# A change to a kernel

A Trainium2 kernel in raw Bass. Each change is traced through the code before it is run; then its result is given, and at the end why.

## The inputs

From the reference program:

~~~python
kernel_name = 'mk_macaron_d2_jaxref_r8_bc55f7'
~~~

The reference program's inputs, by name, type and shape:

~~~text
L0_attn_x: float32 [8, 512, 128]
L0_attn_Wq: float32 [1024, 128]
L0_attn_Wk: float32 [1024, 128]
L0_attn_Wv: float32 [1024, 128]
L0_attn_Wo: float32 [128, 1024]
L0_attn_bo: float32 [128]
L0_ffn_w_gate: float32 [352, 128]
L0_ffn_w_up: float32 [352, 128]
L0_ffn_w_down: float32 [128, 352]
L1_attn_w_qkv: float32 [6, 128, 384]
L1_attn_w_out: float32 [6, 128, 128]
L1_attn_b_out: float32 [6, 128]
L1_attn_gamma: float32 [6, 128]
L1_attn_beta: float32 [6, 128]
L1_ffn_Wg: float32 [8, 128]
L1_ffn_W1: float32 [8, 256, 128]
L1_ffn_W2: float32 [8, 256, 128]
L1_ffn_W3: float32 [8, 128, 256]
~~~

## The kernel

This version passes the check below. Parts that the changes do not touch are left out, as marked.

~~~python
from contextlib import ExitStack
import concourse.bass as bass
from concourse import mybir
F32 = mybir.dt.float32
I32 = mybir.dt.int32
F16 = mybir.dt.float16
BF16 = mybir.dt.bfloat16
ALU = mybir.AluOpType
ACT = mybir.ActivationFunctionType
AX = mybir.AxisListType
ds = bass.ds
P = 128
NB = 8
TPB = 4
SEQ = TPB * P
NT = NB * TPB
HEADS, DH = 16, 64
# ... lines 18 to 21 left out
BLK = 16
E = 8
EH = 256
DEPTH = 6
REGION = NT * P + P
NTILES = 2 * NT + 8
DUMP = NTILES * P
ROW = 144
LN_EPS = 1e-5
SM_EPS = 1e-10
W_ATTN = 64.0
# ... lines 33 to 39 left out
    def __init__(self, eng, sem, base=0):
        self.eng, self.sem, self.base, self.n = eng, sem, base, 0
    def link(self, ins):
        self.n += 1
        ins.then_inc(self.sem, 1)
        self.eng.wait_ge(self.sem, self.base + self.n)
LN_LINKS = 15
FP4_LINKS = 8
def ln_stats(nc, ch, src, w, summed=False):
# ... lines 49 to 54 left out
    var, y, s, mean, gap = (w[x][:, 0:n] for x in ("var", "rstd", "tmp", "mean", "gap"))
    v.tensor_tensor(mean, even[:, :, 1], odd[:, :, 1], ALU.add)
    v.tensor_tensor(gap, even[:, :, 1], odd[:, :, 1], ALU.subtract)
    ch.link(v.scalar_tensor_tensor(out=s, in0=even[:, :, 2], scalar=P * LN_EPS, in1=odd[:, :, 2], op0=ALU.add, op1=ALU.add))
    v.tensor_scalar(mean, mean, 0.5, None, ALU.mult)
    ch.link(v.scalar_tensor_tensor(out=gap, in0=gap, scalar=0.25, in1=gap, op0=ALU.mult, op1=ALU.mult))
    ch.link(v.scalar_tensor_tensor(out=var, in0=s, scalar=1.0 / P, in1=gap, op0=ALU.mult, op1=ALU.add))
# ... lines 62 to 64 left out
        ch.link(v.scalar_tensor_tensor(out=s, in0=s, scalar=-0.5, in1=var, op0=ALU.mult, op1=ALU.mult))
        ch.link(v.scalar_tensor_tensor(out=y, in0=s, scalar=1.5, in1=y, op0=ALU.add, op1=ALU.mult))
def ln_rstd_on_pool(nc, ch, w):
    p = nc.gpsimd
    even, odd = w["stats"][:, :, 0:3], w["stats"][:, :, 3:6]
    var, y, s, mean, gap = (w[x][:] for x in ("var", "rstd", "tmp", "mean", "gap"))
# ... lines 71 to 83 left out
        last = p.tensor_tensor(y, y, s, ALU.mult)
        ch.link(last)
def ln_apply(nc, src, dst, w, first=0):
    for t in range(src.shape[1]):
        c = slice(first + t, first + t + 1)
        last = nc.vector.tensor_scalar(dst[:, t, :], src[:, t, :], w["mean"][:, c], w["rstd"][:, c], ALU.subtract, ALU.mult)
    return last
def layer_norm(nc, ch, src, dst, w, summed=False):
    ln_stats(nc, ch, src, w, summed)
    ch.link(ln_apply(nc, src, dst, w))
def fp4_grid(nc, ch, src, q, scale, w):
# ... lines 95 to 99 left out
    wide = lambda a: a.unsqueeze(2).to_broadcast([P, nb, BLK])
    ch.link(nc.vector.tensor_reduce(amax, blk(src), AX.X, ALU.max, apply_absolute_value=True))
# ... lines 102 to 120 left out
    ch.link(nc.vector.scalar_tensor_tensor(out=ratio, in0=square, scalar=FLOOR, in1=ratio, op0=ALU.add, op1=ALU.add))
# ... lines 122 to 126 left out
def ln_scratch(sb, tag, n=TPB):
    return {"stats": sb(f"{tag}_stats", [P, n, 6]), **{x: sb(f"{tag}_{x}", [P, n]) for x in ("mean", "gap", "var", "rstd", "tmp")}}
GATE_BATCHES = 2
GATE_TILES = GATE_BATCHES * TPB
GATE_CHUNKS = NT // GATE_TILES
def gate_store(s, split_weights):
    wide = [P, GATE_TILES, E]
    store = {n: s.sb(f"gate_{n}", wide) for n in ("rest", "key", "is1", "is2", "at1", "at2", "place")}
    store.update({n: s.sb(f"gate_{n}", [P, GATE_TILES]) for n in ("v1", "v2", "k1", "ex", "p1", "shift")})
    store["chosen"] = [s.sb(f"gate_chosen{i}", wide, F16) for i in range(2)]
    store["xTb"] = [split_weights[:, i, :] for i in range(2)]
    store["logits"] = s.sb("gate_logits", [P, NT, E])
    store["before"], store["here"] = s.sb("gate_before", [P, GATE_CHUNKS + 1, E], F16), s.sb("gate_here", [P, E])
# ... lines 140 to 145 stand in the diff
    return slice(c * GATE_TILES, (c + 1) * GATE_TILES)
def gate_constants(nc, pool, gate, rows, first, last):
    p = nc.gpsimd
    p.memset(gate["earlier"][:], 1.0)
    p.memset(gate["ones"][:], 1.0)
    p.memset(gate["before"][:, 0, :], 0.0)
    for k in range(2):
        p.memset(rows[k][:, :, P:ROW], 0.0)
# ... lines 154 to 157 left out
                    pattern=[[1, P]], channel_multiplier=-1)
# ... lines 159 to 167 stand in the diff
    ch.link(nc.gpsimd.tensor_tensor(gate["shift"][:], w["mean"][:], w["rstd"][:], ALU.mult))
# ... lines 169 to 177 stand in the diff
    return last
def gate_logits(nc, mem, out, b):
    for t in range(TPB):
        last = nc.tensor.matmul(out[:, t * E:(t + 1) * E], mem["gate"]["xTb"][b % 2][:, t * P:(t + 1) * P], mem["wgT"][:], start=True,
                                stop=True)
    return last
def gate_pick(nc, ch, mem, src, value, onehot):
    v, gate = nc.vector, mem["gate"]
    wide = [P, GATE_TILES, E]
    bc = lambda a: a.unsqueeze(2).to_broadcast(wide)
    ch.link(v.tensor_reduce(value[:], src, AX.X, ALU.max))
    ch.link(v.tensor_tensor(onehot[:], src, bc(value[:]), ALU.is_equal))
    ch.link(v.tensor_tensor(gate["key"][:], onehot[:], mem["rank"][:].unsqueeze(1).to_broadcast(wide), ALU.mult))
    ch.link(v.tensor_reduce(gate["k1"][:], gate["key"][:], AX.X, ALU.max))
    ch.link(v.tensor_tensor(onehot[:], gate["key"][:], bc(gate["k1"][:]), ALU.is_equal))
def gate_first_choice(nc, ch, mem, lg):
    gate_pick(nc, ch, mem, lg, mem["gate"]["v1"], mem["gate"]["is1"])
def gate_second_choice(nc, ch, mem, lg):
    v, gate = nc.vector, mem["gate"]
    ch.link(v.scalar_tensor_tensor(out=gate["rest"][:], in0=gate["is1"][:], scalar=-3e38, in1=lg, op0=ALU.mult, op1=ALU.add))
    gate_pick(nc, ch, mem, gate["rest"][:], gate["v2"], gate["is2"])
    return v.tensor_tensor(gate["v2"][:], gate["v2"][:], gate["v1"][:], ALU.subtract)
def gate_chosen(nc, gate, c):
    return nc.vector.tensor_tensor(gate["chosen"][c % 2][:], gate["is1"][:], gate["is2"][:], ALU.add)
def gate_count(nc, ch, gate, c):
    ch.link(nc.vector.tensor_reduce(gate["here"][:], gate["chosen"][c % 2][:].rearrange("p t e -> p e t"), AX.X, ALU.add))
    return nc.vector.tensor_tensor(gate["before"][:, c + 1, :], gate["before"][:, c, :], gate["here"][:], ALU.add)
def gate_weights(nc, ch, gate, rows, c):
    v, own = nc.vector, gate_rows(c)
    ch.link(v.tensor_scalar(gate["p1"][:], gate["ex"][:], 1.0, None, ALU.add))
    ch.link(v.reciprocal(rows[0][:, own, P + 1:P + 2].rearrange("p t o -> p (t o)"), gate["p1"][:]))
    v.tensor_tensor(rows[1][:, own, P + 1], gate["ex"][:], rows[0][:, own, P + 1], ALU.mult)
def gate_places(nc, gate, out, c):
    sel, n = gate["chosen"][c % 2], GATE_TILES * E
    nc.tensor.matmul(out[:, 0:n], gate["earlier"][:], sel[:].rearrange("p t e -> p (t e)"), start=True, stop=False, skip_group_check=True)
    nc.tensor.matmul(out[:, 0:n].rearrange("p (t e) -> p t e", e=E), gate["ones"][:],
                     gate["before"][:, c, :].unsqueeze(1).to_broadcast([P, GATE_TILES, E]), start=False, stop=False, skip_group_check=True)
    for t in range(GATE_TILES - 1):
        later = GATE_TILES - 1 - t
        last = nc.tensor.matmul(out[:, (t + 1) * E:n].rearrange("p (t e) -> p t e", e=E), gate["ones"][:],
                                sel[:, t, :].unsqueeze(1).to_broadcast([P, later, E]), start=False, stop=(t == GATE_TILES - 2),
                                skip_group_check=True)
    return last
def gate_slots(nc, ch, gate, ranks, c):
    v = nc.vector
    wide = [P, GATE_TILES, E]
    ch.link(v.tensor_tensor(gate["place"][:], ranks.rearrange("p (t e) -> p t e", e=E),
                            gate["step"][:, 0:E].unsqueeze(1).to_broadcast(wide), ALU.add))
    v.tensor_tensor(gate["at1"][:], gate["is1"][:], gate["place"][:], ALU.mult)
    ch.link(v.tensor_tensor(gate["at2"][:], gate["is2"][:], gate["place"][:], ALU.mult))
    v.tensor_reduce(gate["slot_f"][:, 0, :], gate["at1"][:], AX.X, ALU.add)
    ch.link(v.tensor_reduce(gate["slot_f"][:, 1, :], gate["at2"][:], AX.X, ALU.add))
    return v.tensor_copy(gate["slot"][:, :, gate_rows(c)], gate["slot_f"][:])
class Scope:
    def __init__(self, nc, ctx, tag):
        self.nc, self.ctx, self.tag, self.sems = nc, ctx, tag, []
    def sb(self, name, shape, dt=F32):
        return self.ctx.enter_context(self.nc.sbuf_tensor(f"{self.tag}_{name}", shape, dt))
# ... lines 236 to 238 left out
    def sem(self, name):
        self.sems.append(self.ctx.enter_context(self.nc.semaphore(f"{self.tag}_{name}")))
        return self.sems[-1]
def clear_spent(sp, mem):
    for sem in mem["spent"]:
        sp.sem_clear(sem)
def load_stage(nc, mem, dram):
    with ExitStack() as ctx:
# ... lines 247 to 258 left out
        with nc.Block() as block:
# ... lines 260 to 282 left out
            def _(pool):
                ident = mem["ident"]
# ... lines 285 to 313 left out
                        last = nc.tensor.transpose(banks[i][:, j * P:(j + 1) * P], src[:, j * P:(j + 1) * P], mem["ident"][:])
                    last.then_inc(turned, 1)
        mem["spent"] = s.sems
def ffn_stage(nc, mem, tag, splits=(), w_loaded=None, dram=None, ahead=None, gate=None):
    UT = 2
    SIZES = (2, 4, 4, 4, 2)
    FIRST = (0, 2, 6, 10, 14)
    GROUPS = len(SIZES)
    UNITS = NT // UT
# ... lines 323 to 326 left out
    halves_before = [sum(halves[:g]) for g in range(GROUPS)]
# ... lines 328 to 336 left out
    with ExitStack() as ctx:
# ... lines 338 to 340 left out
        shift = s.sb("shift", [P, NT])
        called = s.sb("called", [P, 1])
# ... lines 343 to 356 left out
        hqT = [s.sb(f"hqT{i}", [P, UT, INTER_PAD]) for i in range(2)]
        gated, up, turn_h = (s.bank(n, UT) for n in ("gate", "up", "turn_h"))
        turn_x, down = s.bank("turn_x"), s.bank("down")
        (chain, known, centred, xn_done, xr_done, xs_done, xg_done, xq_done, x_turned, xqT_ready) = (s.sem(n) for n in (
            "chain", "known", "centred", "xn_done", "xr_done", "xs_done", "xg_done", "xq_done", "x_turned", "xqT_ready"))
        (gu_done, silu_done, h_done, hr_done, hs_done, hg_done, hq_done, h_turned, hqT_ready, down_done, added, padded, w_scaled,
         w_hi) = (s.sem(n) for n in ("gu_done", "silu_done", "h_done", "hr_done", "hs_done", "hg_done", "hq_done", "h_turned",
                                     "hqT_ready", "down_done", "added", "padded", "w_scaled", "w_hi"))
# ... lines 365 to 375 stand in the diff
                clear_spent(sp, mem)
                if dram is None:
                    return
                sp.dma_start(mem["w12T"][:, :, 0:EH], dram["w1T"]).then_inc(mem["moe_w_loaded"], 16)
                sp.dma_start(mem["w12T"][:, :, EH:2 * EH], dram["w2T"]).then_inc(mem["moe_w_loaded"], 16)
                sp.dma_start(mem["w3T"][:], dram["w3T"].rearrange("e (j p) d -> p e j d", p=P)).then_inc(mem["moe_w_loaded"], 16)
                sp.dma_start(mem["wgT"][:], dram["wgT"]).then_inc(mem["moe_w_loaded"], 16)
# ... lines 383 to 387 left out
                sp.dma_start(mem["boutb"][:], dram["b_out"].to_broadcast([P, DEPTH, P])).then_inc(mem["l1_w_loaded"], 16)
            @block.vector
            def _(dve):
# ... lines 391 to 419 left out
                def stats(first, last):
                    dve.wait_ge(added, last)
                    for t in range(first * UT, last * UT):
                        done = v.bn_stats(mem["x_stats"][:, t, :], mem["x"][:, t, :])
                    return done
                ln_stats(nc, ch, mem["x"][:], lnw, True)
                v.tensor_scalar(shift[:], lnw["mean"][:], -1.0, None, ALU.mult).then_inc(known, 1)
# ... lines 427 to 436 left out
                counted = 0
                for n in range(UNITS):
# ... lines 439 to 441 left out
                    v.sem_inc(h_done, 1)
# ... lines 443 to 450 left out
                    elif n in ratio_at:
# ... lines 452 to 483 stand in the diff
                nc.gpsimd.memset(hq[1][:, :, INTER:INTER_PAD], 0.0).then_inc(padded, 1)
                def x_rescale(g, j):
                    pool.wait_ge(xg_done, g + 1 - READY)
                    if g > READY:
                        pool.wait_ge(x_turned, halves_before[g])
# ... lines 489 to 494 left out
                gate_chain = Chain(pool, gate_links)
                if gate:
                    gate_constants(nc, pool, gate, rows, gate_first, gate_set)
                for n in range(UNITS):
# ... lines 499 to 507 left out
                    nc.gpsimd.tensor_tensor(
                        hq[i][:, :, 0:INTER].rearrange("p t (b k) -> p t b k", k=BLK),
# ... lines 510 to 519 stand in the diff
                        pool.wait_ge(w_hi, k + 1)
                        nc.gpsimd.tensor_tensor(lo, src, hi, ALU.subtract)
            @block.scalar
            def _(act):
                def silu_gate(n):
                    act.wait_ge(gu_done, n + 1)
                    nc.scalar.activation(silu[:], gated[:, :, 0:INTER], ACT.Silu).then_inc(silu_done, 1)
                def h_squares(n):
                    act.wait_ge(hr_done, n + 1)
                    nc.scalar.activation(h_square[:], h_ratio[:], ACT.Square, scale=CURVE).then_inc(hs_done, 1)
                def x_squares(g):
                    act.wait_ge(xr_done, g + 1 - READY)
                    n = SIZES[g] * UT * P
                    nc.scalar.activation(x_square[:, 0:n], x_ratio[:, 0:n], ACT.Square, scale=CURVE).then_inc(xs_done, 1)
                def h_out(n):
                    act.wait_ge(h_turned, n + 1)
                    nc.scalar.copy(hqT[n % 2][:], turn_h[:, :, 0:INTER_PAD]).then_inc(hqT_ready, 1)
                def x_out(g, j):
                    act.wait_ge(x_turned, halves_before[g] + j + 1)
                    nc.scalar.copy(xqT[g % 2][:, j * HALF:(j + 1) * HALF], turn_x[:]).then_inc(xqT_ready, 1)
                def norm(g, first, last):
# ... lines 541 to 543 left out
                    for k in range(first, min(last, 2 * n)):
                        c = start + k % n
                        if k < n:
                            done = nc.scalar.activation(xn[:, k, :], mem["x"][:, c, :], ACT.Identity, bias=shift[:, c:c + 1])
                            if k == n - 1:
                                done.then_inc(centred, 1)
                                act.wait_ge(centred, g - 1)
                        else:
                            done = nc.scalar.activation(xn[:, k - n, :], xn[:, k - n, :], ACT.Identity, scale=lnw["rstd"][:, c:c + 1])
                            if k == 2 * n - 1:
                                done.then_inc(xn_done, 1)
# ... lines 555 to 566 left out
                for n in range(UNITS):
# ... lines 568 to 585 left out
                    if 0 <= k < len(splits):
                        src, hi, lo, scale = splits[k]
                        if phase == 0:
                            if k == 0:
                                act.wait_ge(*w_loaded)
                            nc.scalar.mul(src, src, scale).then_inc(w_scaled, 1)
# ... lines 592 to 610 stand in the diff
            def _(pe):
                def gate_up(n):
                    g = group_of[n]
                    u = n - FIRST[g]
                    if u % 2 == 0:
                        pe.wait_ge(xqT_ready, halves_before[g] + u // 2 + 1)
                    for t in range(UT):
                        lhs = xqT[g % 2][:, (u * UT + t) * P:(u * UT + t + 1) * P]
# ... lines 619 to 621 left out
                def turn(g, j):
                    if g < READY:
                        pe.wait_ge(mem["ahead_done"], 3)
                    else:
# ... lines 626 to 631 stand in the diff
                    last.then_inc(x_turned, 1)
                def turn_units(n):
# ... lines 634 to 637 left out
                    for t in range(UT):
                        for j in range(3):
                            last = nc.tensor.transpose(turn_h[:, t, j * P:(j + 1) * P], hq[i][:, t, j * P:(j + 1) * P],
                                                       mem["ident"][:])
                    last.then_inc(h_turned, 1)
                def way_down(n):
# ... lines 644 to 646 left out
                    for t in range(UT):
                        for j in range(3):
# ... lines 649 to 654 stand in the diff
                for n in range(UNITS):
                    if n + 1 < UNITS:
                        pe.wait_ge(h_done, n + 1)
                        gate_up(n + 1)
                    if n:
# ... lines 660 to 686 stand in the diff
        s = Scope(nc, ctx, tag)
        lnw = ln_scratch(s.sb, "ln", NT)
        if summed:
            lnw["stats"] = mem["x_stats"]
# ... lines 691 to 693 left out
        shift = s.sb("shift", [P, NT])
        chain, known, xn_dve, xn_act, t_done, x_hi, x_lo = (s.sem(n) for n in (
            "chain", "known", "xn_dve", "xn_act", "t_done", "x_hi", "x_lo"))
        cols = lambda b: slice(b * SEQ, (b + 1) * SEQ)
        with nc.Block() as block:
# ... lines 699 to 724 left out
            def _(act):
                def high(b):
                    act.wait_ge(t_done, b + 1)
                    nc.scalar.copy(mem["xT"][:, 0, cols(b)], turned[b % RING][:]).then_inc(x_hi, 1)
                act.wait_ge(known, 1)
                for b in range(NB):
                    if b >= RING:
                        act.wait_ge(t_done, b - RING + 1)
                    for t in (1, 3):
                        c = b * TPB + t
                        last = nc.scalar.activation(xn[b % RING][:, t, :], mem["x"][:, c, :], ACT.Identity, bias=shift[:, c:c + 1],
                                                    scale=lnw["rstd"][:, c:c + 1])
# ... lines 737 to 748 left out
                        last = nc.tensor.transpose(turned[b % RING][:, t * P:(t + 1) * P], xn[b % RING][:, t, :], mem["ident"][:])
                    last.then_inc(t_done, 1)
        mem["spent"] = s.sems
def attn_stage(nc, mem, tag, splits=(), ahead=None):
    with ExitStack() as ctx:
# ... lines 754 to 758 left out
        QUAD = P // 4
# ... lines 760 to 771 left out
        ones = mem["spare"][:, 0:QUAD]
# ... lines 773 to 784 left out
        pv, sums, proj, out = (s.bank(n) for n in ("pv", "sums", "proj", "out"))
# ... lines 786 to 797 left out
        with nc.Block() as block:
# ... lines 799 to 812 left out
            def _(pool):
# ... lines 814 to 818 left out
                for g in range(PAIRS_ALL):
# ... lines 820 to 822 left out
                    for kt in range(1, TPB):
                        for head in range(2):
                            acc = psum[g % 2][:, head, :]
                            before = pT[g % 2][:, head, 0, :] if kt == 1 else acc
# ... lines 827 to 935 left out
                nc.vector.tensor_tensor(own[:], mem["ident"][:, 0:TPB], mem["ident"][:, DH:DH + TPB], ALU.add)\
# ... lines 937 to 1046 left out
            def _(pe):
                XY = [(0, 0), (0, 1), (1, 0)]
                def scores(g, qt):
# ... lines 1050 to 1053 left out
                    for head in range(2):
                        rows = halves[head]
# ... lines 1056 to 1063 left out
                    nc.tensor.transpose(max_bank, nmax[:], mem["ident"][:]).then_inc(m_done, 1)
                def scores_turned(g, kt):
# ... lines 1066 to 1069 left out
                    for n, (k_of, q_of) in enumerate(((high_of, high_of), (high_of, low_of), (low_of, high_of))):
                        for head in range(2):
                            if n == 0 and (g or kt):
                                pe.wait_ge(exp_done, 8 * g + 2 * kt + head - 1)
                            rows = halves[head]
                            nc.tensor.matmul(turned[head][:], k_of[1][k][rows, tile], q_of[0][k][rows, :], start=(n == 0), stop=False)
                def less_maximum(g, kt):
                    if kt == 0:
                        pe.wait_ge(m_out, g + 1)
                    for head in range(2):
                        rows = halves[head]
# ... lines 1081 to 1142 left out
                for g in PERIODS:
                    for kt in range(TPB):
# ... lines 1145 to 1166 left out
                        elif kt == 3:
                            if live(g - 1):
                                values(g - 1, 3)
                            if live(g):
                                project(g, 2)
# ... lines 1172 to 1181 stand in the diff
    DESTS = 5
    GROUPS = NTILES // TPB
    PAIRS_ALL = NTILES // 2
    with ExitStack() as ctx:
        s = Scope(nc, ctx, tag)
        lnw = ln_scratch(s.sb, "ln", NT)
        if summed:
# ... lines 1189 to 1195 stand in the diff
        reach, first = s.sb("reach", [1, NTILES, E]), s.sb("first", [1, NTILES, E])
        of, since, cap = s.sb("of", [1, NTILES]), s.sb("since", [1, NTILES]), s.sb("cap", [1, 1])
        tile_expert, tile_row = s.sb("tile_expert", [1, NTILES], I32), s.sb("tile_row", [1, NTILES], I32)
        xin = [s.sb(f"xin{i}", [P, TPB, ROW]) for i in range(RING)]
        x16 = [s.sb(f"x16_{i}", [P, 2, SEQ], F16) for i in range(2)]
# ... lines 1201 to 1211 left out
        (chain, consts, xn_done, t_done, x_out, l_done, l_out, copied, gap_done, ex_done, sel_done, rank_done, slot_done,
         summed_up, counted, count_out, padded, scattered) = (s.sem(n) for n in (
             "chain", "consts", "xn_done", "t_done", "x_out", "l_done", "l_out", "copied", "gap_done", "ex_done",
             "sel_done", "rank_done", "slot_done", "summed_up", "counted", "count_out", "padded", "scattered"))
        x_turned, x_hi, x_lo, hid_done, silu_done, g_done, g_turned, g_hi, g_lo, y_done, y_half, y_out, dest_done, added, both = (
            s.sem(n) for n in ("x_turned", "x_hi", "x_lo", "hid_done", "silu_done", "g_done", "g_turned", "g_hi", "g_lo",
                               "y_done", "y_half", "y_out", "dest_done", "added", "both"))
        x_in = [s.sem(f"x_in{i}") for i in range(RING)]
        scat = [s.sem(f"scat{i}") for i in range(YS)]
        y_loaded = [s.sem(f"y_loaded{b}") for b in range(NB)]
        dram_rows, dram_y = mem["dram_rows"], mem["dram_y"]
# ... lines 1223 to 1225 left out
        with nc.Block() as block:
            @block.sync
            def _(sp):
                clear_spent(sp, mem)
                sp.wait_ge(count_out, 1)
                for e in range(E):
                    n = sp.value_load(count_i[0:1, e:e + 1], min_val=0, max_val=NT * P)
                    sp.dma_start(dram_rows[ds(n + e * REGION, P), :], pad[:]).then_inc(padded, 16)
                n = sp.value_load(count_i[0:1, E - 1:E], min_val=0, max_val=NT * P)
                sp.dma_start(dram_rows[ds(n + ((E - 1) * REGION + P), P), :], pad[:]).then_inc(padded, 16)
                def rows_of(n):
                    _, found = nc.values_load_multi_w_load_instructions(tile_row[0:1, n * TPB:(n + 1) * TPB], engines=[mybir.EngineType.SP],
                                                                        min_val=0, max_val=E * REGION, skip_runtime_bounds_check_because="the table is made on the chip within these bounds")
# ... lines 1239 to 1245 stand in the diff
                        sp.wait_ge(x_turned, n - RING + 1)
                        sp.wait_ge(dest_done, n - RING + 1)
                    found = ahead.pop(0)
                    for t in range(TPB):
                        sp.dma_start(xin[n % RING][:, t, :], dram_rows[ds(found[t], P), :]).then_inc(x_in[n % RING], 16)
                    if n + 2 < GROUPS:
                        ahead.append(rows_of(n + 2))
# ... lines 1253 to 1255 left out
                for b in range(NB):
                    for k in range(2):
                        sp.dma_start(rows[k][:, tiles(b), 0:P], by_token[:, b, k, :, :]).then_inc(y_loaded[b], 16)
# ... lines 1259 to 1263 left out
            @block.gpsimd
            def _(pool):
# ... lines 1266 to 1274 stand in the diff
                nc.gpsimd.memset(pad[:], 0.0)
                nc.gpsimd.iota(dump[:], pattern=[[P, NTILES]], base=0, channel_multiplier=1).then_inc(consts, 1)
                for c in range(DONE, CHUNKS):
                    pool.wait_ge(slot_done, c - DONE + 1)
                    pool.wait_ge(copied, CB * (c - DONE + 1))
                    send(c)
# ... lines 1281 to 1287 left out
            def _(dve):
                ch = Chain(dve, chain)
                v = nc.vector
                def gate_of(c):
# ... lines 1292 to 1294 left out
                    gate_second_choice(nc, ch, mem, logits[:, gate_rows(c), :]).then_inc(gap_done, 1)
                    if n >= 2:
                        dve.wait_ge(rank_done, n - 1)
                    gate_chosen(nc, gate, c).then_inc(sel_done, 1)
                    dve.wait_ge(sel_done, n + 1)
                    gate_count(nc, ch, gate, c).then_inc(summed_up, 1)
# ... lines 1301 to 1303 left out
                    gate_slots(nc, ch, gate, rank_bank[c % 2][:, 0:GATE_TILES * E], c).then_inc(slot_done, 1)
# ... lines 1305 to 1312 left out
                def x_low(n):
                    dve.wait_ge(x_hi, n + 1)
                    nc.vector.tensor_tensor(x16[n % 2][:, 1, :], xb[:], x16[n % 2][:, 0, :], ALU.subtract).then_inc(x_lo, 1)
# ... lines 1316 to 1326 left out
                def g_low(q):
                    dve.wait_ge(g_hi, q + 1)
                    nc.vector.tensor_tensor(g16[q % 4][:, 1, :], gt[q % 2][:], g16[q % 4][:, 0, :], ALU.subtract).then_inc(g_lo, 1)
# ... lines 1330 to 1465 left out
                        last = nc.tensor.transpose(xb[:, t * P:(t + 1) * P], xin[n % RING][:, t, 0:P], mem["ident"][:])
# ... lines 1467 to 1531 left out
                        last = nc.tensor.matmul(whole, mem["ident"][:], rows[k][:, tiles(b), 0:P], start=(k == 0), stop=(k == 1))
                    last.then_inc(both, 1)
        mem["spent"] = s.sems
def linear_attn_stage(nc, mem, tag):
    with ExitStack() as ctx:
# ... lines 1537 to 1560 left out
        gate, rows = mem["gate"], mem["rows"]
# ... lines 1562 to 1565 left out
        with nc.Block() as block:
# ... lines 1567 to 1639 left out
            def _(pool):
# ... lines 1641 to 1663 left out
                for b in range(GATE_BATCHES):
                    normed = rows[0][:, batch(b), 0:P]
                    wide = lambda n: gate["ln"][n][:, batch(b)].unsqueeze(2).to_broadcast([P, TPB, P])
                    links.link(nc.gpsimd.tensor_tensor(normed, mem["x"][:, batch(b), :], wide("mean"), ALU.subtract))
                    nc.gpsimd.tensor_tensor(normed, normed, wide("rstd"), ALU.mult).then_inc(gate_xn, 1)
            @block.scalar
            def _(act):
                act.wait_ge(mem["l1_w_loaded"], 16 * 6)
                for s in SLOTS:
# ... lines 1673 to 1675 left out
                    if live(s + 1):
                        l = (s + 1) // NB
                        act.wait_ge(th_done, s + 2)
                        nc.scalar.activation(hT[(s + 1) % 6][:], th[:], ACT.Identity, bias=mem["betaT"][:, l:l + 1],
                                             scale=mem["gammaT"][:, l:l + 1]).then_inc(hT_done, 1)
# ... lines 1681 to 1709 left out
            def _(pe):
                mm = nc.tensor.matmul
                pe.wait_ge(mem["l1_w_loaded"], 16 * 6)
                for s in SLOTS:
# ... lines 1714 to 1724 left out
                            last = nc.tensor.transpose(th[:, tiles[t]], xn[(s + 1) % 4][:, t, :], mem["ident"][:])
# ... lines 1726 to 1744 left out
                            last = nc.tensor.transpose(etb[:, tiles[t]], eq[(s - 1) % 2][:, tiles[t]], mem["ident"][:])
# ... lines 1746 to 1752 left out
                    if STEPS + 1 <= s < STEPS + 3:
                        b = s - STEPS - 1
                        pe.wait_ge(gate_xn, b + 1)
                        pe.wait_ge(hT_done, STEPS)
                        pe.wait_ge(eq_done, STEPS)
                        gate_turn(nc, mem, (th, qb[0])[b], b).then_inc(gate_t, 1)
# ... lines 1759 to 1765 left out
                pe.wait_ge(gate_x, GATE_BATCHES)
                gate_logits(nc, mem, qb[1], 0)
                gate_logits(nc, mem, qb[1][:, TPB * E:], 1).then_inc(gate_l, 1)
                pe.wait_ge(ek_done, STEPS)
                pe.wait_ge(gate_sel, 1)
                gate_places(nc, gate, kb, 0).then_inc(gate_rank, 1)
# ... lines 1772 to 1785 left out
def macaron_kernel(nc, dram, out, stages):
    with ExitStack() as ctx:
        s = Scope(nc, ctx, "m")
        row_store = [s.sb("rows0", [P, NT, ROW]), s.sb("rows1", [P, 6 * HEADS * DH])]
        first_use = row_store[0][:].rearrange("p t c -> p (t c)")
        mem = {
            "x": s.sb("x", [P, NT, P]), "ident": s.sb("ident", [P, P]),
            "rank": s.sb("rank", [P, E]), "x_stats": s.sb("x_stats", [P, NT, 6]),
            "wguT": s.sb("wguT", [P, 2 * INTER]), "wdT": s.sb("wdT", [P, INTER_PAD]),
            "woT": s.sb("woT", [P, PAIRS, P]), "wo16": s.sb("wo16", [P, 2, PAIRS, P], F16), "bo": s.sb("bo", [P, P]),
            "w12T": s.sb("w12T", [P, E, 2 * EH]), "w12_16": s.sb("w12_16", [P, 2, E, 2 * EH], F16),
# ... lines 1797 to 1803 stand in the diff
            "w_attn": row_store[1][:, 0:3 * HEADS * DH].rearrange("p (i n) -> p i n", i=3),
            "w_attn16": row_store[1][:, 3 * HEADS * DH:].bitcast(F16).rearrange("p (i a n) -> p i a n", i=3, a=2),
            "spare": first_use[:, NT * P:],
            "rows": [row_store[0][:], row_store[1][:, 0:NT * ROW].rearrange("p (t c) -> p t c", c=ROW)],
            "dram_rows": nc.dram_tensor("by_expert", [E * REGION + P, ROW], F32, kind="Internal").ap(),
            "dram_y_all": nc.dram_tensor("by_token", [DUMP + 2 * NT * P, P], F32, kind="Internal").ap(),
# ... lines 1810 to 1819 left out
        def second_ffn():
            mem["gate"] = gate_store(s, mem["w12T"])
            ffn_stage(nc, mem, "f1", ahead=mem["ahead"], gate=mem["gate"])
        run = {
# ... lines 1824 to 1830 stand in the diff
        }
        for name in stages:
            run[name]()
STAGES = ("load", "ffn0", "norm0", "attn", "ffn1", "moe0", "lin", "moe1", "finish")
# ... lines 1835 to 1859 left out
~~~

## The check

Each version is built for the chip and then run in the instruction-level simulator with its race detector on. The run must end, and the outputs must be finite and agree with the reference within bounds. A version can fail by a data race, a semaphore race, a deadlock, NaN or inf, wrong values, a read of memory that it has not written, or a refusal by the build. The simulator fills memory that was never written with NaN and refuses most reads of bytes that still belong to an earlier tile.

## Change 1, to the kernel above

~~~diff
--- before.py
+++ after.py
@@ -140,6 +140,8 @@
     store["slot"], store["slot_f"] = s.sb("gate_slot", [P, 2, NT], I32), s.sb("gate_slot_f", [P, 2, GATE_TILES])
     store["earlier"], store["ones"] = s.sb("gate_earlier", [P, P], F16), s.sb("gate_ones", [P, P], F16)
     store["step_i"], store["step"] = s.sb("gate_step_i", [P, E + NTILES], I32), s.sb("gate_step", [P, E + NTILES])
+    store["at"] = s.sb("gate_at", [P, 2, GATE_TILES, E])
+    store["four"], store["two"] = s.sb("gate_four", [P, 2, GATE_TILES, 4]), s.sb("gate_two", [P, 2, GATE_TILES, 2])
     store["ln"] = ln_scratch(s.sb, "gate_ln", GATE_TILES)
     return store
 def gate_rows(c):
@@ -159,9 +161,9 @@
     for k in range(2):
         p.iota(rows[k].bitcast(I32)[:, :, P:P + 1], pattern=[[P, NT], [1, 1]], base=DUMP + k * NT * P, channel_multiplier=1)
     p.tensor_copy(gate["step"][:], gate["step_i"][:]).then_inc(last, 1)
-def gate_rstd(nc, ch, gate, x_stats):
+def gate_rstd(nc, ch, gate, x_stats, c=0):
     w = dict(gate["ln"])
-    w["stats"] = x_stats[:, gate_rows(0), :]
+    w["stats"] = x_stats[:, gate_rows(c), :]
     ln_rstd_on_pool(nc, ch, w)
 def gate_shift(nc, ch, gate):
     w = gate["ln"]
@@ -169,9 +171,50 @@
     return nc.gpsimd.tensor_scalar(gate["shift"][:], gate["shift"][:], -1.0, 0.0, ALU.mult, ALU.add)
 def gate_norm(nc, gate, x, rows, b):
     for t in range(b * TPB, (b + 1) * TPB):
-        last = nc.scalar.activation(rows[0][:, t, 0:P], x[:, t, :], ACT.Identity, bias=gate["shift"][:, t:t + 1],
-                                    scale=gate["ln"]["rstd"][:, t:t + 1])
+        c = t % GATE_TILES
+        last = nc.scalar.activation(rows[0][:, t, 0:P], x[:, t, :], ACT.Identity, bias=gate["shift"][:, c:c + 1],
+                                    scale=gate["ln"]["rstd"][:, c:c + 1])
     return last
+def fold_on_pool(nc, ch, src, wide, narrow, out, op):
+    p = nc.gpsimd
+    ch.link(p.tensor_tensor(wide, src[..., 0:4], src[..., 4:8], op))
+    ch.link(p.tensor_tensor(narrow, wide[..., 0:2], wide[..., 2:4], op))
+    return p.tensor_tensor(out, narrow[..., 0:1], narrow[..., 1:2], op)
+def pool_pick(nc, ch, mem, src, value, onehot):
+    p, gate = nc.gpsimd, mem["gate"]
+    wide = [P, GATE_TILES, E]
+    bc = lambda a: a.unsqueeze(2).to_broadcast(wide)
+    four, two = gate["four"][:, 0], gate["two"][:, 0]
+    ch.link(fold_on_pool(nc, ch, src, four, two, value[:].unsqueeze(2), ALU.max))
+    ch.link(p.tensor_tensor(onehot[:], src, bc(value[:]), ALU.is_equal))
+    ch.link(p.tensor_tensor(gate["key"][:], onehot[:], mem["rank"][:].unsqueeze(1).to_broadcast(wide), ALU.mult))
+    ch.link(fold_on_pool(nc, ch, gate["key"], four, two, gate["k1"][:].unsqueeze(2), ALU.max))
+    ch.link(p.tensor_tensor(onehot[:], gate["key"][:], bc(gate["k1"][:]), ALU.is_equal))
+def pool_choose(nc, ch, mem, c):
+    p, gate = nc.gpsimd, mem["gate"]
+    lg = gate["logits"][:, gate_rows(c), :]
+    pool_pick(nc, ch, mem, lg, gate["v1"], gate["is1"])
+    ch.link(p.tensor_scalar(gate["rest"][:], gate["is1"][:], -3e38, 0.0, ALU.mult, ALU.add))
+    ch.link(p.tensor_tensor(gate["rest"][:], gate["rest"][:], lg, ALU.add))
+    pool_pick(nc, ch, mem, gate["rest"][:], gate["v2"], gate["is2"])
+    return p.tensor_tensor(gate["v2"][:], gate["v2"][:], gate["v1"][:], ALU.subtract)
+def pool_chosen(nc, gate, c):
+    return nc.gpsimd.tensor_tensor(gate["chosen"][c % 2][:], gate["is1"][:], gate["is2"][:], ALU.add)
+def pool_count(nc, ch, gate, c):
+    by_expert = gate["chosen"][c % 2][:].rearrange("p t e -> p e t")
+    ch.link(fold_on_pool(nc, ch, by_expert, gate["four"][:, 0], gate["two"][:, 0], gate["here"][:].unsqueeze(2), ALU.add))
+    return nc.gpsimd.tensor_tensor(gate["before"][:, c + 1, :], gate["before"][:, c, :], gate["here"][:], ALU.add)
+def pool_slots(nc, ch, gate, c):
+    p = nc.gpsimd
+    wide = [P, GATE_TILES, E]
+    ch.link(p.tensor_tensor(gate["place"][:], gate["place"][:], gate["step"][:, 0:E].unsqueeze(1).to_broadcast(wide), ALU.add))
+    p.tensor_tensor(gate["at"][:, 0], gate["is1"][:], gate["place"][:], ALU.mult)
+    ch.link(p.tensor_tensor(gate["at"][:, 1], gate["is2"][:], gate["place"][:], ALU.mult))
+    ch.link(fold_on_pool(nc, ch, gate["at"], gate["four"][:], gate["two"][:], gate["slot_f"][:].unsqueeze(3), ALU.add))
+    return p.tensor_copy(gate["slot"][:, :, gate_rows(c)], gate["slot_f"][:])
+def send_row(nc, mem, t, k):
+    return nc.gpsimd.indirect_dma_start(mem["dram_rows"], bass.IndirectOffsetOnAxis(mem["gate"]["slot"][:, k, t:t + 1], 0),
+                                        mem["rows"][k][:, t, :], None)
 def gate_turn(nc, mem, out, b):
     for t in range(TPB):
         last = nc.tensor.transpose(out[:, t * P:(t + 1) * P], mem["rows"][0][:, b * TPB + t, 0:P], mem["ident"][:])
@@ -365,11 +408,16 @@
         (gate_first, gate_set, gate_links, gate_stats, gate_known, gate_xn, gate_t, gate_x, gate_l, gate_gap, gate_ex,
          gate_sel, gate_sum, gate_rank) = (s.sem(f"gate_{n}") for n in (
              "first", "set", "links", "stats", "known", "xn", "t", "x", "l", "gap", "ex", "sel", "sum", "rank"))
+        own_out, own_gap, own_ex, own_sel, own_sum, own_rank, own_ranked, own_weights, own_slots = (s.sem(f"own_{n}") for n in (
+            "out", "gap", "ex", "sel", "sum", "rank", "ranked", "weights", "slots"))
         rows = mem["rows"]
         turned_logits = turn_x[:, 0:GATE_TILES * E].rearrange("p (t e) -> p t e", e=E)
-        STATS_AT = 8
-        NORM_AT = 10
-        TURN_AT = FIRST[GROUPS - 1] - 1
+        STATS_AT = (8, 12)
+        NORM_AT = {9: (0,), 10: (1,), 14: (2, 3)}
+        TURN_AT = {10: 0, 11: 1, UNITS - 1: 2}
+        CHOOSE_AT, SLOTS_AT = 12, 13
+        SEND_AT = {SLOTS_AT + 1: range(0, 4), SLOTS_AT + 2: range(4, 2 * GATE_TILES)}
+        ranks_bank = down[:, UT * P:UT * P + GATE_TILES * E]
         with nc.Block() as block:
             @block.sync
             def _(sp):
@@ -452,32 +500,38 @@
                         x_ratios(ratio_at[n])
                     elif n in rounded_at:
                         x_round(rounded_at[n])
-                    elif gate and n == STATS_AT:
-                        stats(counted, GATE_TILES // UT).then_inc(gate_stats, 1)
-                        counted = GATE_TILES // UT
+                    elif gate and n in STATS_AT:
+                        upto = (STATS_AT.index(n) + 1) * (GATE_TILES // UT)
+                        stats(counted, upto).then_inc(gate_stats, 1)
+                        counted = upto
                     elif n >= 4:
                         stats(counted, min(counted + 2, n - 3))
                         counted = min(counted + 2, n - 3)
+                    if gate and n == SLOTS_AT + 1:
+                        dve.wait_ge(own_ex, 1)
+                        dve.wait_ge(gate_set, 1)
+                        gate_weights(nc, ch, gate, rows, 0)
+                        v.sem_inc(own_weights, 1)
                     dve.wait_ge(hs_done, n + 1)
                     fp4_round(nc, ch, h_ratio[:], h_square[:], hg[i][:]).then_inc(hg_done, 1)
                 for n in range(UNITS - 3, UNITS):
                     add(n)
                     stats(counted, n + 1)
                     counted = n + 1
-                    if gate and n == UNITS - 3:
-                        dve.wait_ge(gate_l, 1)
+                    if gate and n == UNITS - 2:
+                        dve.wait_ge(gate_l, 2)
+                        dve.wait_ge(own_slots, 1)
                         gate_first_choice(nc, ch, mem, turned_logits)
-                    elif gate and n == UNITS - 2:
-                        gate_second_choice(nc, ch, mem, turned_logits).then_inc(gate_gap, 1)
-                        gate_chosen(nc, gate, 0).then_inc(gate_sel, 1)
-                        dve.wait_ge(gate_sel, 1)
-                        gate_count(nc, ch, gate, 0).then_inc(gate_sum, 1)
                 if gate:
+                    gate_second_choice(nc, ch, mem, turned_logits).then_inc(gate_gap, 1)
+                    gate_chosen(nc, gate, 1).then_inc(gate_sel, 1)
+                    dve.wait_ge(gate_sel, 1)
+                    dve.wait_ge(own_sum, 1)
+                    gate_count(nc, ch, gate, 1).then_inc(gate_sum, 1)
                     dve.wait_ge(gate_ex, 1)
-                    dve.wait_ge(gate_set, 1)
-                    gate_weights(nc, ch, gate, rows, 0)
+                    gate_weights(nc, ch, gate, rows, 1)
                     dve.wait_ge(gate_rank, 1)
-                    gate_slots(nc, ch, gate, turn_x[:, SEQ // 2:SEQ // 2 + GATE_TILES * E], 0)
+                    gate_slots(nc, ch, gate, turn_x[:, SEQ // 2:SEQ // 2 + GATE_TILES * E], 1)
             @block.gpsimd
             def _(pool):
                 nc.gpsimd.memset(hq[0][:, :, INTER:INTER_PAD], 0.0).then_inc(padded, 1)
@@ -510,10 +564,29 @@
                         hg[i][:].rearrange("p (t b k) -> p t b k", t=UT, k=BLK),
                         hsc[i][:].rearrange("p (t b) -> p t b", t=UT).unsqueeze(3)
                         .to_broadcast([P, UT, INTER // BLK, BLK]), ALU.mult).then_inc(hq_done, 1)
-                    if gate and n == STATS_AT:
+                    if gate and n == STATS_AT[0]:
                         pool.wait_ge(gate_stats, 1)
                         gate_rstd(nc, gate_chain, gate, mem["x_stats"])
                         gate_shift(nc, gate_chain, gate).then_inc(gate_known, 1)
+                    elif gate and n == CHOOSE_AT:
+                        pool.wait_ge(own_out, 1)
+                        pool_choose(nc, gate_chain, mem, 0).then_inc(own_gap, 1)
+                        pool_chosen(nc, gate, 0).then_inc(own_sel, 1)
+                        pool.wait_ge(own_sel, 1)
+                        pool_count(nc, gate_chain, gate, 0).then_inc(own_sum, 1)
+                    elif gate and n == SLOTS_AT:
+                        pool.wait_ge(gate_stats, 2)
+                        pool.wait_ge(gate_xn, GATE_BATCHES)
+                        gate_rstd(nc, gate_chain, gate, mem["x_stats"], 1)
+                        gate_shift(nc, gate_chain, gate).then_inc(gate_known, 1)
+                        pool.wait_ge(own_ranked, 1)
+                        pool_slots(nc, gate_chain, gate, 0).then_inc(own_slots, 1)
+                    if gate and n in SEND_AT:
+                        pool.wait_ge(own_slots, 1)
+                        pool.wait_ge(own_weights, 1)
+                        pool.wait_ge(own_out, 2)
+                        for m in SEND_AT[n]:
+                            send_row(nc, mem, m // 2, m % 2).then_inc(mem["rows_sent"], 16)
                     k, phase = divmod(n - SPLITS_FROM, 2)
                     if phase == 1 and 0 <= k < len(splits):
                         src, hi, lo, scale = splits[k]
@@ -592,19 +665,34 @@
                         else:
                             act.wait_ge(w_scaled, k + 1)
                             nc.scalar.copy(hi, src).then_inc(w_hi, 1)
-                    if gate and NORM_AT <= n < NORM_AT + GATE_BATCHES:
-                        act.wait_ge(gate_known, 1)
+                    if gate and n in NORM_AT:
+                        act.wait_ge(gate_known, 1 + NORM_AT[n][0] // GATE_BATCHES)
                         act.wait_ge(gate_set, 1)
-                        gate_norm(nc, gate, mem["x"], rows, n - NORM_AT).then_inc(gate_xn, 1)
-                    if gate and n == NORM_AT + GATE_BATCHES:
+                        for b in NORM_AT[n]:
+                            gate_norm(nc, gate, mem["x"], rows, b).then_inc(gate_xn, 1)
+                    if gate and n in TURN_AT:
+                        b = TURN_AT[n]
+                        act.wait_ge(gate_t, b + 1)
+                        nc.scalar.copy(gate["xTb"][b % 2][:], turn_x[:]).then_inc(gate_x, 1)
+                    if gate and n == CHOOSE_AT - 1:
+                        act.wait_ge(gate_l, 1)
+                        nc.scalar.copy(gate["logits"][:, gate_rows(0), :], turned_logits).then_inc(own_out, 1)
+                    elif gate and n == CHOOSE_AT:
                         act.wait_ge(gate_xn, GATE_BATCHES)
-                        nc.scalar.copy(rows[1][:, gate_rows(0), 0:P], rows[0][:, gate_rows(0), 0:P])
-                    if gate and TURN_AT <= n < TURN_AT + GATE_BATCHES:
-                        b = n - TURN_AT
-                        act.wait_ge(gate_t, b + 1)
-                        nc.scalar.copy(gate["xTb"][b][:], turn_x[:]).then_inc(gate_x, 1)
+                        nc.scalar.copy(rows[1][:, gate_rows(0), 0:P], rows[0][:, gate_rows(0), 0:P]).then_inc(own_out, 1)
+                    elif gate and n == SLOTS_AT:
+                        act.wait_ge(own_gap, 1)
+                        nc.scalar.activation(gate["ex"][:], gate["v2"][:], ACT.Exp).then_inc(own_ex, 1)
+                        nc.scalar.activation(called[:], mem["ident"][:, 0:1], ACT.Silu)
+                        act.wait_ge(own_rank, 1)
+                        nc.scalar.copy(gate["place"][:], ranks_bank.rearrange("p (t e) -> p t e", e=E)).then_inc(own_ranked, 1)
+                if gate:
+                    act.wait_ge(gate_t, 2 * GATE_BATCHES)
+                    nc.scalar.copy(gate["xTb"][1][:], turn_x[:]).then_inc(gate_x, 1)
                 h_out(UNITS - 1)
                 if gate:
+                    act.wait_ge(gate_xn, 2 * GATE_BATCHES)
+                    nc.scalar.copy(rows[1][:, gate_rows(1), 0:P], rows[0][:, gate_rows(1), 0:P])
                     act.wait_ge(gate_gap, 1)
                     nc.scalar.activation(gate["ex"][:], gate["v2"][:], ACT.Exp).then_inc(gate_ex, 1)
             @block.tensor
@@ -626,6 +714,8 @@
                         pe.wait_ge(xq_done, made(g) + j + 1)
                     if halves_before[g] + j:
                         pe.wait_ge(xqT_ready, halves_before[g] + j)
+                    if gate and g == GROUPS - 1:
+                        pe.wait_ge(own_out, 1)
                     for t in range(GT // 2):
                         c = j * HALF + t * P
                         last = nc.tensor.transpose(turn_x[:, t * P:(t + 1) * P], xq_of(g)[:, c:c + P], mem["ident"][:])
@@ -649,6 +739,17 @@
                             last = nc.tensor.matmul(down[:, t * P:(t + 1) * P], hqT[n % 2][:, t, j * P:(j + 1) * P],
                                                     mem["wdT"][:, j * P:(j + 1) * P], start=(j == 0), stop=(j == 2))
                     last.then_inc(down_done, 1)
+                def gate_turned(b):
+                    pe.wait_ge(gate_xn, b + 1)
+                    pe.wait_ge(xqT_ready, halves_before[GROUPS - 1] + b // GATE_BATCHES)
+                    if b:
+                        pe.wait_ge(gate_x, b)
+                    gate_turn(nc, mem, turn_x, b).then_inc(gate_t, 1)
+                def gate_product(c):
+                    pe.wait_ge(mem["moe_w_loaded"], 64)
+                    pe.wait_ge(gate_x, GATE_BATCHES * (c + 1))
+                    gate_logits(nc, mem, turn_x, 0)
+                    gate_logits(nc, mem, turn_x[:, TPB * E:], 1).then_inc(gate_l, 1)
                 pe.wait_ge(padded, 2)
                 turn(0, 0)
                 gate_up(0)
@@ -660,27 +761,27 @@
                         turn_units(n - 1)
                     for g, j in turns_at.get(n, ()):
                         turn(g, j)
-                    if gate and TURN_AT <= n < TURN_AT + GATE_BATCHES:
-                        b = n - TURN_AT
-                        pe.wait_ge(gate_xn, b + 1)
-                        pe.wait_ge(xqT_ready, halves_before[GROUPS - 1] + 1)
-                        if b:
-                            pe.wait_ge(gate_x, b)
-                        gate_turn(nc, mem, turn_x, b).then_inc(gate_t, 1)
+                    if gate and n in TURN_AT:
+                        gate_turned(TURN_AT[n])
                     if n >= 2:
                         way_down(n - 2)
+                    if gate and n == CHOOSE_AT - 1:
+                        gate_product(0)
+                    elif gate and n == SLOTS_AT:
+                        pe.wait_ge(gate_set, 1)
+                        pe.wait_ge(own_sel, 1)
+                        gate_places(nc, gate, down[:, UT * P:], 0).then_inc(own_rank, 1)
                 if gate:
-                    pe.wait_ge(mem["moe_w_loaded"], 64)
-                    pe.wait_ge(gate_x, GATE_BATCHES)
-                    gate_logits(nc, mem, turn_x, 0)
-                    gate_logits(nc, mem, turn_x[:, TPB * E:], 1).then_inc(gate_l, 1)
+                    gate_turned(3)
                 way_down(UNITS - 2)
+                if gate:
+                    gate_product(1)
                 turn_units(UNITS - 1)
                 way_down(UNITS - 1)
                 if gate:
-                    pe.wait_ge(gate_set, 1)
                     pe.wait_ge(gate_sel, 1)
-                    gate_places(nc, gate, turn_x[:, SEQ // 2:], 0).then_inc(gate_rank, 1)
+                    pe.wait_ge(own_sum, 1)
+                    gate_places(nc, gate, turn_x[:, SEQ // 2:], 1).then_inc(gate_rank, 1)
         mem["spent"] = s.sems
 def norm_stage(nc, mem, tag, summed=False):
     with ExitStack() as ctx:
@@ -1172,10 +1273,10 @@
                             if live(g + 1):
                                 max_turned(g + 1)
         mem["spent"] = s.sems
-def expert_stage(nc, mem, tag, out=None, summed=False, sums=False):
+def expert_stage(nc, mem, tag, out=None, summed=False, sums=False, done=1, sent=0):
     CB = GATE_BATCHES
     CHUNKS = GATE_CHUNKS
-    DONE = 1
+    DONE = done
     FIRST_B = DONE * CB
     RING = 3
     YS = 4
@@ -1189,7 +1290,7 @@
             lnw["stats"] = mem["x_stats"]
         rows = mem["rows"]
         gate = mem["gate"]
-        xTb, logits, slot, ones, before, step = (gate[n] for n in ("xTb", "logits", "slot", "ones", "before", "step"))
+        xTb, logits, ones, before, step = (gate[n] for n in ("xTb", "logits", "ones", "before", "step"))
         pad = s.sb("pad", [P, ROW])
         count_i = s.sb("count_i", [1, E], I32)
         need, start = s.sb("need", [1, 2 * E]), [s.sb(f"start{i}", [1, 2 * E]) for i in range(2)]
@@ -1239,7 +1340,9 @@
                     return found
                 ahead = [rows_of(0), rows_of(1)]
                 sp.wait_ge(padded, 16 * (E + 1))
-                sp.wait_ge(scattered, 16 * 2 * NT)
+                sp.wait_ge(scattered, 16 * 2 * (NT - sent * GATE_TILES))
+                if sent:
+                    sp.wait_ge(mem["rows_sent"], 16 * 2 * sent * GATE_TILES)
                 for n in range(GROUPS):
                     if n >= RING:
                         sp.wait_ge(g_done, TPB * (n - RING + 1))
@@ -1266,9 +1369,9 @@
                 def send(c):
                     for t in range(c * GATE_TILES, (c + 1) * GATE_TILES):
                         for k in range(2):
-                            nc.gpsimd.indirect_dma_start(dram_rows, bass.IndirectOffsetOnAxis(slot[:, k, t:t + 1], 0), rows[k][:, t, :],
-                                                         None).then_inc(scattered, 16)
-                send(0)
+                            send_row(nc, mem, t, k).then_inc(scattered, 16)
+                for c in range(sent, DONE):
+                    send(c)
                 nc.gpsimd.memset(need[:, E:2 * E], 0.0)
                 nc.gpsimd.memset(start[0][:, 0:E], 0.0)
                 nc.gpsimd.memset(start[1][:, 0:E], 0.0)
@@ -1797,7 +1900,7 @@
             "w3_16": s.sb("w3_16", [P, E, EH // P, 2, P], F16), "w3T": s.sb("w3T", [P, E, EH // P, P]), "wgT": s.sb("wgT", [P, E]),
             "wqkv": s.sb("wqkv", [P, DEPTH, 3 * P]), "wv1T": s.sb("wv1T", [P, DEPTH, P]), "wout": s.sb("wout", [P, DEPTH, P]),
             "gammaT": s.sb("gammaT", [P, DEPTH]), "betaT": s.sb("betaT", [P, DEPTH]), "boutb": s.sb("boutb", [P, DEPTH, P]),
-            "ahead": s.sb("ahead", [P, 3 * SEQ]), "ahead_done": s.sem("ahead_done"),
+            "ahead": s.sb("ahead", [P, 3 * SEQ]), "ahead_done": s.sem("ahead_done"), "rows_sent": s.sem("rows_sent"),
             "x_loaded": s.sem("x_loaded"), "attn_w_loaded": s.sem("attn_w_loaded"), "moe_w_loaded": s.sem("moe_w_loaded"),
             "l1_w_loaded": s.sem("l1_w_loaded"), "stored": s.sem("stored"),
             "xT": first_use[:, 0:NT * P].bitcast(F16).rearrange("p (a n) -> p a n", a=2),
@@ -1824,7 +1927,7 @@
             "load": lambda: load_stage(nc, mem, dram),
             "ffn0": lambda: ffn_stage(nc, mem, "f0", attn_splits, (mem["attn_w_loaded"], 16 * 5), dram), "norm0": lambda: norm_stage(nc, mem, "n0", True),
             "attn": lambda: attn_stage(nc, mem, "at", moe_splits, mem["ahead"]), "ffn1": second_ffn,
-            "moe0": lambda: expert_stage(nc, mem, "m0", summed=True, sums=True),
+            "moe0": lambda: expert_stage(nc, mem, "m0", summed=True, sums=True, done=2, sent=1),
             "lin": lambda: linear_attn_stage(nc, mem, "la"),
             "moe1": lambda: expert_stage(nc, mem, "m1", out_tiles, summed=True), "finish": lambda: finish_stage(nc, mem),
             "store": lambda: store_stage(nc, mem, out_tiles),
~~~

### Trace

1. Hunks in order.
 - `gate_store`: new SBUF `at`, `four`, `two`: 512 + 256 + 128 = 896 bytes per partition. Small growth.
 - `gate_rstd` gains `c`; `gate_norm` indexes shift and rstd by `t % 8`.
 - New Pool helpers: `fold_on_pool`, `pool_pick`, `pool_choose`, `pool_chosen`, `pool_count`, `pool_slots`, `send_row`.
 - `ffn_stage`: nine `own_*` semaphores, new schedule constants, and `ranks_bank` = `down[:, 256:320]`.
 - DVE: stats at n = 8 and 12, weights for chunk 0 at 14, tail for chunk 1.
 - Pool: choose at 12, slots at 13, sends at 14 and 15.
 - ACT: norms at 9, 10, 14; turns at 10, 11, 15 and the tail; logits, rows and ranks copies.
 - PE: `own_out` wait before the last group's turn; `gate_turned`, `gate_product`, `gate_places`.
 - `expert_stage`: `done`, `sent`, `rows_sent`; moe0 takes `done=2, sent=1`.

2. Shapes of the folds. For logits `src` is [P,8,8], `four[:, 0]` is [P,8,4], `two[:, 0]` is [P,8,2], and the output is [P,8,1]. For the count, `by_expert` is [P,e,t] with t = 8, so the same sizes hold. For slots, `at` [P,2,8,8] folds to [P,2,8,4], [P,2,8,2] and `slot_f` unsqueezed to [P,2,8,1]. All are SBUF, so Pool never touches PSUM; the ranks reach it through ACT's copy into `place`. Each fold's intermediate is linked before its reader, and callers link or signal the last one.

3. Can a stats call have an empty range, leaving `done` unbound? At n = 8, `upto` = 4; at n = 12, `upto` = 8. The ordinary branch at 9, 10, 11 gives at most 6, 7, 8, and it does not run in a ratio or round iteration. The sets `ratio_at` and `rounded_at` are in left-out lines. Group starts 6 and 10 are four apart, and two iterations per group would leave at most 6 before n = 12. The same call form existed at n = 8. No printed line shows an empty range.

4. Dependencies through chunk 0.
 - ACT 9 and 10 raise `gate_xn` to 1 and 2, under `gate_known` 1.
 - PE 10 turns batch 0; ACT 10 copies it (`gate_x` 1). PE 11 waits `gate_x` 1 and turns batch 1; ACT 11 copies it (`gate_x` 2).
 - PE 11 then runs `gate_product(0)`, `gate_l` 1. ACT 11 copies logits, `own_out` 1.
 - Pool 12 waits `own_out` 1, and yields `own_gap`, `own_sel`, `own_sum`.
 - PE 13 waits `own_sel`, gives `own_rank`. ACT 13 waits `own_gap`, then `own_rank`, gives `own_ranked`. Pool 13 finishes slots.
 Does Pool 13 block ACT 14's norm? It signals `gate_known` 2 before waiting `own_ranked`. No cycle appears.

5. Could `turn(4, 0)` deadlock on `pe.wait_ge(own_out, 1)`? `gate_up(14)` at PE 13 needs it, so it stands at n ≤ 12, and `own_out` 1 needs PE 11's product. At n = 12 it is satisfied; at n = 11 it would precede the product. `turns_at` is left out. Unit 14's input is first needed at 13, and the last admissible place is 12; nothing printed puts it earlier.

6. Reuse of scratch.
 - `shift` and `ln`: Pool 13 waits `gate_xn` 2, so ACT has read them.
 - `xTb[0]` for batch 2: ACT 15 waits `gate_t` 3, after PE has finished `gate_product(0)`.
 - `is1`, `place`, `key`: DVE's tail waits `own_slots` 1.
 - `v2`: DVE 14 waited `own_ex`, so the first Exp has read it.
 - `ex`: the second Exp waits `gate_gap`, after DVE's weights for chunk 0.
 - `before` and `here`: DVE and PE both wait `own_sum`.
 `turn_x` for b = 2, 3 needs `xqT_ready` halves + 1 and the earlier `gate_x`.

7. Does `v.sem_inc(own_weights, 1)` fire before the unlinked `v.tensor_tensor(rows[1]...)` lands? The Trainium skill's PSUM page says a sequencer increment is not a completion signal for earlier engine work. Pool reads that column in the send DMA. The send comes after Pool's multiply of `hg[14 % 2]`, which consumes `fp4_round(...).then_inc(hg_done, 1)` of DVE 14. That signal sits on a later VectorE instruction of a strict FIFO queue, with chained waits in between. The exact Pool wait is left out, but the multiply needs the fifteenth `hg_done`. A second path covers the column.

8. The `down` bank. PE 13 writes columns 256 to 320 after `way_down(11)`, while DVE's `add(11)` reads columns 0 to 255. The Trainium skill's PSUM page makes PE write against DVE read in one bank × quadrant a collision, whatever the columns. The tail loop adds 13 to 15, so `add(11)` belongs to DVE 14. DVE 14 needs `silu_done` 15. If ACT issues silu 14 in its iteration 14, this follows ACT 13's ranks copy, which follows `own_rank`; ACT's queue is FIFO. Then `add(11)` and `way_down(12)`, which follows `h_done` 15, both come later. The positions of silu and add are in left-out lines; if silu 14 ran in ACT 13, the order would be gone. The matching `silu_gate(n)` and `h_squares(n)` forms fit the safe order.

9. Accumulation in that bank: `start=True` in `gate_places` clears bits, not data, and `way_down(11)` is finished. `way_down(12)` starts its own groups after the ranks are read. The sums stay intact.

10. Tail. PE: `gate_turned(3)` needs `gate_x` 3 (ACT 15); ACT's tail copy gives 4; `way_down(14)`; `gate_product(1)`; `turn_units(15)`. ACT's `h_out(15)` follows that copy. DVE adds 14 before waiting `gate_l` 2. `gate_places(1)` writes `turn_x` only after `gate_sel`, when the logits have been read.

11. Sends: 4 + 12 = 16 DMAs, 16 × 16 = 256, and SP waits 16·2·1·8 = 256. Moe0 sends chunks 1, 2, 3: 48 × 16 = 768 = 16·2·(32 − 8). Moe1 has `sent=0`: 1024. `rows_sent` lives in `mem` and is not in the cleared list. Rows, slots and index columns of tiles 0 to 7 are complete by `own_out` 2, `own_slots` and `gate_set`, and later writes go to other tiles until SP's waits.

12. Weighing: no certain fault follows from printed lines. The riskiest new access is `gate_places` into `down` beside `add(11)`, closed by ACT's `act.wait_ge(own_rank, 1)` ahead of the next silu, on the likely placement. The forecast is a pass, with a PSUM bank race as the main remaining risk.

Verdict before the run: it passes the check (chance of passing: 64 in 100).

### Result

The version was refused by the build.

~~~text
AssertionError: tensor_tensor on nc.gpsimd: max with in0 dt.float32, in1 dt.float32 and out dt.float32 has no Pool-engine datapath: with a floating-point out the Pool engine runs only pow, or add, subtract and mult on floating-point inputs (neuron-cc: NCC_IBIR766 "the Pool engine only supports pow/add/subtract/mult for float TensorTensor", or NCC_IXCG966 / NCC_IXCG083 when in0 is a 32- or 64-bit integer); use nc.vector.tensor_tensor
  line 573, in _: pool_choose(nc, gate_chain, mem, 0).then_inc(own_gap, 1)
  line 196, in pool_choose: pool_pick(nc, ch, mem, lg, gate["v1"], gate["is1"])
  line 188, in pool_pick: ch.link(fold_on_pool(nc, ch, src, four, two, value[:].unsqueeze(2), ALU.max))
  line 180, in fold_on_pool: ch.link(p.tensor_tensor(wide, src[..., 0:4], src[..., 4:8], op))
~~~

## Trying a fix

The message refuses `max` in a Pool `tensor_tensor` on fp32 with a floating-point out. Only pow, add, subtract and mult remain there. Change 1 set it off in `pool_pick`: its first `fold_on_pool` passes `ALU.max`. The same slip follows in both `ALU.is_equal` lines and in the fold of `key`, and `pool_choose` calls `pool_pick` twice. The repair must supply exact maxima and comparisons, since a maximum made by subtract and add could round and miss its own logit. VectorE already has them in `gate_first_choice` and `gate_second_choice`. Placed after `fp4_round` of iteration 12, they run no earlier than Pool's choice would have. Pool then waits `own_gap` and keeps the sum, count and slots, whose folds only add.

~~~diff
--- before.py
+++ after.py
@@ -181,22 +181,4 @@
     ch.link(p.tensor_tensor(narrow, wide[..., 0:2], wide[..., 2:4], op))
     return p.tensor_tensor(out, narrow[..., 0:1], narrow[..., 1:2], op)
-def pool_pick(nc, ch, mem, src, value, onehot):
-    p, gate = nc.gpsimd, mem["gate"]
-    wide = [P, GATE_TILES, E]
-    bc = lambda a: a.unsqueeze(2).to_broadcast(wide)
-    four, two = gate["four"][:, 0], gate["two"][:, 0]
-    ch.link(fold_on_pool(nc, ch, src, four, two, value[:].unsqueeze(2), ALU.max))
-    ch.link(p.tensor_tensor(onehot[:], src, bc(value[:]), ALU.is_equal))
-    ch.link(p.tensor_tensor(gate["key"][:], onehot[:], mem["rank"][:].unsqueeze(1).to_broadcast(wide), ALU.mult))
-    ch.link(fold_on_pool(nc, ch, gate["key"], four, two, gate["k1"][:].unsqueeze(2), ALU.max))
-    ch.link(p.tensor_tensor(onehot[:], gate["key"][:], bc(gate["k1"][:]), ALU.is_equal))
-def pool_choose(nc, ch, mem, c):
-    p, gate = nc.gpsimd, mem["gate"]
-    lg = gate["logits"][:, gate_rows(c), :]
-    pool_pick(nc, ch, mem, lg, gate["v1"], gate["is1"])
-    ch.link(p.tensor_scalar(gate["rest"][:], gate["is1"][:], -3e38, 0.0, ALU.mult, ALU.add))
-    ch.link(p.tensor_tensor(gate["rest"][:], gate["rest"][:], lg, ALU.add))
-    pool_pick(nc, ch, mem, gate["rest"][:], gate["v2"], gate["is2"])
-    return p.tensor_tensor(gate["v2"][:], gate["v2"][:], gate["v1"][:], ALU.subtract)
 def pool_chosen(nc, gate, c):
     return nc.gpsimd.tensor_tensor(gate["chosen"][c % 2][:], gate["is1"][:], gate["is2"][:], ALU.add)
@@ -515,4 +497,9 @@
                     dve.wait_ge(hs_done, n + 1)
                     fp4_round(nc, ch, h_ratio[:], h_square[:], hg[i][:]).then_inc(hg_done, 1)
+                    if gate and n == CHOOSE_AT:
+                        dve.wait_ge(own_out, 1)
+                        own_logits = gate["logits"][:, gate_rows(0), :]
+                        gate_first_choice(nc, ch, mem, own_logits)
+                        gate_second_choice(nc, ch, mem, own_logits).then_inc(own_gap, 1)
                 for n in range(UNITS - 3, UNITS):
                     add(n)
@@ -570,6 +557,5 @@
                         gate_shift(nc, gate_chain, gate).then_inc(gate_known, 1)
                     elif gate and n == CHOOSE_AT:
-                        pool.wait_ge(own_out, 1)
-                        pool_choose(nc, gate_chain, mem, 0).then_inc(own_gap, 1)
+                        pool.wait_ge(own_gap, 1)
                         pool_chosen(nc, gate, 0).then_inc(own_sel, 1)
                         pool.wait_ge(own_sel, 1)
~~~

No printed Pool `tensor_tensor` keeps max or `is_equal`. Both one-hot masks are linked before the subtract that raises `own_gap`, so Pool and ScalarE read finished data, and VectorE's later reuse waits for `own_ex` and `own_slots`. VectorE now waits for `own_out` 1 after iteration 12, which needs PE 11 and ACT 11; left-out waits could still close a cycle. Other new Pool forms and the shared `down` bank have not yet been tested, so a hidden second fault is the larger risk. Chance of passing: 66 in 100.

The patched version failed with a data race.

~~~text
PsumBankConflict: PSUM bank conflict (core 0): DVE READ(f1_down) and the earlier PE WRITE(f1_down) both use PSUM bank 7, partitions 0-31, and nothing orders them: the earlier instruction is PE instruction #5908 and engine DVE is only synchronized with PE instructions through #5899. Two engines may not access one 2048-byte PSUM bank within the same 32-partition quadrant at the same time, reads included and whether or not their bytes overlap (here partitions 0-127 on PE and 0-127 on DVE): the bank is one single-ported RAM per partition and the hardware does not arbitrate. On trn2 the NEFF runs to completion and NRT reports TRAINIUM_NC_ERROR_TYPE_PSUM_COLLISION (NRT_EXEC_COMPLETED_WITH_ERR, code 1004), a colliding read can return corrupted data and a colliding Activation or DVE write is mostly dropped; measured for every pairing of a PE write, an Activation read or write and a DVE read or write in one block, clean across quadrants and across banks. Order the two with a semaphore wait, or put them on different banks. (neuron-cc's scheduler fences such pairs, in a pass concourse does not 
~~~

### A second try, on top of the first

The build refusal is gone, and a fault it hid now shows. VectorE reads `down` while synchronized with PE only through #5899; the unordered PE write is #5908, nine later. `gate_places` issues exactly nine matmuls, 2 plus 7, so #5908 is likely its last, after `way_down(11)`. The message is cut at its end. Change 1 set it off by giving `down[:, UT * P:]` the ranks: `down_done` 12 releases VectorE's `add(11)`, likely in iteration 14, and covers none of the nine. Step 8 named this risk. ScalarE's ranks copy shares the bank and may collide as well. The repair can hold VectorE past both accesses. A wait for `own_ranked` ending iteration 13 does so, since that copy follows `own_rank`; it also puts `h_done` 15, hence `way_down(12)`, after the copy.

~~~diff
--- before.py
+++ after.py
@@ -502,4 +502,6 @@
                         gate_first_choice(nc, ch, mem, own_logits)
                         gate_second_choice(nc, ch, mem, own_logits).then_inc(own_gap, 1)
+                    elif gate and n == SLOTS_AT:
+                        dve.wait_ge(own_ranked, 1)
                 for n in range(UNITS - 3, UNITS):
                     add(n)
~~~

The wait orders `add(11)` after both the nine PE writes and the ScalarE read. It should not deadlock: `own_ranked` needs PE 13 and ScalarE 13, which appear to need nothing of VectorE beyond iteration 13, and `hg_done` 14 is already raised. If `add(11)` ran within iteration 13, the conflict would remain, but the tail's start at unit 13 points to 14. Untested Pool sends and the later stage could still hide another fault. Chance of passing: 74 in 100.

The patched version passed the check.

The last two versions differ only in the `own_ranked` wait, so that wait removes the reported conflict. No run tested its coverage of ScalarE's read separately, and nothing ran on a chip. For the check they cure both faults, giving up Pool's choice and VectorE's freedom to enter iteration 14 before the ranks copy. The place of `add(11)` was inferred past left-out lines. "They run no earlier than Pool's choice would have" is false: VectorE does not wait for Pool's multiply.

## Why change 1 failed

The deciding rule of the refusal is the message's list of Pool `tensor_tensor` operations. It is applied while the instruction is constructed, so semaphores and schedule play no part. Before the change, the choice's maxima and comparisons stood on `nc.vector`, where `gate_pick` takes its maxima by `tensor_reduce`. `fold_on_pool` remains, and its printed calls, in `pool_count` and `pool_slots`, pass `ALU.add`.

The second fault falls under the bank rule that step 8 took from the PSUM page: a PE write and a VectorE read of one bank and quadrant need an order, disjoint columns or not. By the same page a ScalarE read beside a VectorE read needs one too. `down_done` is raised by the last matmul of `way_down`, so it says nothing of matmuls issued after it. Before the change the ranks went into `turn_x`, at the end of the stage, and no printed line put a second product beside the sums in `down`. With the added wait, `own_ranked` follows both the product and its copy.

On a chip. The build refuses this version, so no program exists and nothing reaches a chip.

The trace in hindsight. Step 2 went wrong. It checked the folds' shapes, links and memory ("All are SBUF, so Pool never touches PSUM") and treated that as operand legality; `ALU.max` on float was never checked against the engine. The code gave a hint: the printed Pool `tensor_tensor` calls of the passing kernel use only mult and subtract, while max and `is_equal` stand on `nc.vector`. That pattern called for a doubt, not proof.

Step 8 saw the right pair of accesses but closed it on unseen positions: "The matching `silu_gate(n)` and `h_squares(n)` forms fit the safe order". The race found after the refusal was cleared shows that no such order protects `add(11)`. Step 8 also left ScalarE's ranks copy beside VectorE's read out of its pairs. Both pairs needed an order that printed lines show, or separate banks. Step 9's "after the ranks are read" rests on the same unseen positions. Step 12 rightly named this bank as the main remaining risk.

Step 7 rests on an unprinted Pool wait. The counts in step 11, 256, 768 and 1024, recount correctly.

To carry over. When a change moves elementwise work from VectorE to Pool, check each instruction's operation together with its dtypes against what Pool runs: float `tensor_tensor` there has add, subtract, mult and pow, not max. When it puts a new product into a PSUM bank already in use, find a wait that orders each other engine's access to the same bank and quadrant, and do not rest the order on lines that cannot be seen.
